# A change to a kernel

A Trainium2 kernel in raw Bass. Each change is traced through the code before it is run; then its result is given, and at the end why.

## The inputs

The reference program's inputs, by name, type and shape:

~~~text
x: float32 [2, 1024, 256]
ctx_1024: float32 [2, 77, 256]
mask_Bx1xS2_bk0: bool [2, 1, 77]
mask_BxSxS2_ik0: int32 [2, 1024, 77]
g_xattn: float32 [2]
g_ffn: float32 [2]
L0_xattn_W_out: float32 [256, 256]
L0_xattn_scale: float32 []
L0_xattn_log_C: float32 []
L0_ffn_router_w: float32 [8, 256]
L0_ffn_w1: float32 [256, 3072]
L0_ffn_w2: float32 [3072, 256]
L1_xattn_W_kv: float32 [256, 512]
L1_xattn_b_kv: float32 [512]
L1_xattn_W_q: float32 [256, 256]
L1_xattn_b_q: float32 [256]
L1_xattn_W_o: float32 [256, 256]
L1_xattn_b_o: float32 [256]
L1_ffn_U1: float32 [256, 64]
L1_ffn_V1: float32 [64, 1024]
L1_ffn_b1: float32 [1024]
L1_ffn_U2: float32 [1024, 64]
L1_ffn_V2: float32 [64, 256]
L1_ffn_b2: float32 [256]
~~~

## The kernel

This version passes the check below. Parts that the changes do not touch are left out, as marked.

~~~python
from contextlib import ExitStack
import numpy as np
import concourse.bass as bass
from concourse import mybir
F32 = mybir.dt.float32
F32R = mybir.dt.float32r
BF16 = mybir.dt.bfloat16
I32 = mybir.dt.int32
U32 = mybir.dt.uint32
U8 = mybir.dt.uint8
ALU = mybir.AluOpType
ACT = mybir.ActivationFunctionType
AX = mybir.AxisListType
P = 128
B, S, E = 2, 1024, 256
# ... lines 16 to 25 left out
T = 512
NT = T // P
NB = S // T
BL = B * NB
KE = E // P
# ... lines 31 to 33 left out
UNITS = sum(WIDTHS) // UW
UC = UW // P
UNIT = 2 * (KE + UC) * UW
ZERO = 2 * KE * UW
# ... lines 38 to 45 left out
RANK = 64
NF = 1024 // P
# ... lines 48 to 52 left out
INNER, LOW1, LOW2, ROWS_OUT = ((0, 1), (5, 6)), 2, 3, 7
# ... lines 54 to 59 left out
K_BASE, K_FULL, K_PART, K_LOWER, K_UNITS, K_MORE, K_P, K_ROW, K_PAIR, K_END = (
    int(n) for n in np.cumsum([0, NX, EXPERT_TILES, EXPERT_TILES, (NX + 1) * NX, 2 * NX, 4 * NX, 1, 1, 2]))
C_EYE, C_SAME2, C_SAME8, C_HEAD, C_RANK, C_SUM2, C_SUM8, C_SPREAD, C_MINUS, C_KEY, C_TRI, C_END = (
    int(n) for n in np.cumsum([0, P, 32, P, HG, HG, 32 + HG - 2, 32, T, G * MINUS, ROWS, P]))
# ... lines 64 to 75 left out
def inner_set(m):
    return 0 if m < 3 else m % 2
def rows_of(c):
    return P if c < PAIRS else RL
def flamingo(nc, x, ctx_rows, ctx_t, mask0, mask1, gates, logc, scale0, w_out_t, router_t, w1, w2, wk, wv, bk, bv,
             wq, bq, wo, bo, u1, v1, b1, u2, v2, b2, consts, tables, xd, yd, out):
    stack = ExitStack()
    with stack:
# ... lines 84 to 90 left out
        def over(name, start, at, shape, dt=F32):
            return nc.alloc_sbuf_tensor_at(name, shape, dt, offset=start + 4 * int(at))
# ... lines 93 to 95 left out
        sum2, sum8, spread_head = cst[:, C_SUM2:C_SUM8], cst[:, C_SUM8:C_SPREAD], cst[:, C_SPREAD:C_MINUS]
        minus_head = sb("minus_head", [P, G, MINUS], F32R)
        rows_of_key = sb("rows_of_key", [KEYS, ROWS], BF16)
        ident_b = sb("ident_b", [P, P], BF16)
        minus_half, eps_sb = sb("minus_half", [P, NT]), sb("eps_sb", [P, NT])
        tab = sb("tab", [P, K_END])
        tri, ones = sb("tri", [P, P], BF16), sb("ones", [P, P], BF16)
        base, full_tiles, part_tiles = tab[:, K_BASE:K_FULL], tab[:, K_FULL:K_PART], tab[:, K_PART:K_LOWER]
        lower = tab[:, K_LOWER:K_UNITS].rearrange("p (a b) -> p a b", b=NX)
        unit_step = tab[:, K_UNITS:K_MORE].rearrange("p (n e) -> p n e", n=2)
        more_step = tab[:, K_MORE:K_P].rearrange("p (n e) -> p n e", n=2)
        number, row_of_tile, pair_head = tab[:, K_P:K_ROW], tab[:, K_ROW:K_PAIR], tab[:, K_PAIR:K_END]
        big, big_at = home("big", [P, ZERO + UNITS * UNIT], F32R)
        unit_parts = big[:, ZERO:].rearrange("p (u w a n) -> p u w a n", u=UNITS, w=2, a=2)
        unit_raw = over("unit_raw", big_at, ZERO, [P, UNITS * UNIT]) \
            .rearrange("p (u w a n) -> p u w a n", u=UNITS, w=2, a=2)
        zeros = sb("zeros", [P, E])
        rt_raw = sb("rt_raw", [P, KE, NX])
        w_out_sb = sb("w_out_sb", [P, KE, E])
        wo_sb = wq_raw = w_out_sb
        xr, xr_at = home("xr", [P, KE, T])
        wqh, wql = (over(f"wq{n}", xr_at, n * KE * E, [P, KE, E], F32R) for n in range(2))
        at_late = ZERO + LAST_UNIT * UNIT
        keys_parts, keys_at = home("keys_parts", [P, 2, 2 * B, G, KEYS], F32R)
        kh, kl = keys_parts[:, 0], keys_parts[:, 1]
        vd, vd_at = home("vd", [P, 2 * B, 2, E])
        first_q, first_q_at = home("first_q", [P, 2, G, T], F32R)
        early_x = [over("early_x0", big_at, at_late, [P, 2, KE, T], F32R),
                   over("early_x1", first_q_at, 0, [P, 2, KE, T], F32R)]
        z_late = over("z_late", big_at, 0, [P, NB * NT, 2, E])
        at_x = 2 * NB * NT * E
        first_x = [over("first_x0", vd_at, 0, [P, KE, T], F32R), over("first_x1", keys_at, 0, [P, KE, T], F32R)]
        late_x = over("late_x", big_at, at_x, [P, BL - 1, 2, KE, T], F32R)
# ... lines 129 to 139 stand in the diff
        u2_sb, v2_sb = over("u2_sb", big_at, ends[4], [P, NF, RANK]), over("v2_sb", big_at, ends[5], [P, E])
        late_max = over("late_max", big_at, ends[6], [P, 2, T], F32R)
        b2_rows = over("b2_rows", big_at, ends[7], [P, E])
        bk_sb, bq_sb, b1_sb = sb("bk_sb", [P, G]), sb("bq_sb", [P, G]), sb("b1_sb", [P, NF])
        bo_rows = sb("bo_rows", [P, E])
        gate_raw, gate = sb("gate_raw", [P, 4]), sb("gate", [P, 4])
        cap, scale_raw, scale_q = sb("cap", [P, 3]), sb("scale_raw", [P, 1]), sb("scale_q", [P, 1])
        cT = sb("cT", [P, B, KE, KEYS])
        wk_sb, wv_sb = (over(f"w{n}_sb", first_q_at, c * KE * E, [P, KE, E]) for c, n in enumerate("kv"))
        bv_rows = over("bv_rows", first_q_at, 2 * KE * E, [P, E])
        ctx_wide = over("ctx_wide", first_q_at, 2 * KE * E + E, [P, KE, P + RL])
        mask0_sb = sb("mask0_sb", [P, B, 2], U8)
        ebias = sb("ebias", [P, B, 2])
        mbias = sb("mbias", [P, BL * NT, KEYS], BF16)
        mbT = sb("mbT", [KEYS, B * S], BF16)
        kdh, kdl = sb("kdh", [P, B, G, MINUS], F32R), sb("kdl", [P, B, G, MINUS], F32R)
        xs = sb("xs", [P, BL * NT, E])
        xn, xn_at = home("xn", [P, 4, NT, E])
        z_ring = over("z_ring", xn_at, NT * E, [P, RING, 2, E])
        bstat, mv = sb("bstat", [P, NT, 6]), sb("mv", [P, NT, 2])
        veps, rstd = sb("veps", [P, NT]), sb("rstd", [P, NT])
        work, work_at = home("work", [P, CG, T])
        pr, gl = work[:], work[:, 0:4, :]
        xg = over("xg", work_at, 0, [P, 4, E])
        xt = over("xt", work_at, 4 * E, [P, 2, 2, KE, P], F32R)
        ur = over("ur", work_at, 8 * E, [P, 2, T])
        ht = over("ht", work_at, 8 * E + 2 * T, [P, 2, 2, T], F32R)
        at_mask = ZERO + 8 * UNIT
        mask1_sb = over("mask1_sb", big_at, at_mask, [P, BL * NT, KEYS], I32)
        wide = over("wide", big_at, ZERO + 9 * UNIT, [P, G * MINUS + ROWS + P])
        minus_raw, key_raw = wide[:, 0:G * MINUS], wide[0:KEYS, G * MINUS:G * MINUS + ROWS]
        tri_raw = wide[:, G * MINUS + ROWS:G * MINUS + ROWS + P]
        at, at_at = home("at", [P, G, T])
        inv_sb = sb("inv_sb", [P, P])
        qq = at
        yo = over("yo", at_at, 0, [P, 3, E])
        mxs = sb("mxs", [P, NT, PAIRS, 2, H])
        mx, mxl = sb("mx", [P, NT, H]), sb("mxl", [P, NT, H])
        AT = BL * NT
        odd_sb, one = sb("odd", [P, AT, NX]), sb("one", [P, 2, AT, NX])
# ... lines 180 to 192 left out
        first_max = over("first_max", wide_at, 0, [P, T], F32R)
        bank = stack.enter_context(nc.psum_tensor("bank", [P, 8, 512], F32))
# ... lines 195 to 215 left out
        v1_loaded, v1_split, u1_split = sem("v1_loaded"), sem("v1_split"), sem("u1_split")
# ... lines 217 to 225 left out
        wo_loaded, late_loaded = sem("wo_loaded"), sem("late_loaded")
# ... lines 227 to 255 left out
        low1, low1_high, low1_low = sem("low1"), sem("low1_high"), sem("low1_low")
# ... lines 257 to 266 left out
        order = {key: n for n, key in enumerate(turns)}
        halves = [key for key in turns if key[0] != 1]
        low_order = {key: n for n, key in enumerate(halves)}
# ... lines 270 to 276 left out
        norm_at = {key: n for n, key in enumerate(norms)}
        slot = {(s, i): 0 if s % 2 == 0 else 1 + i % 3 if s == 1 else 1 for s, i in norms}
        bias_at = {key: n + 1 for n, key in enumerate(key for key in norms if key[0] >= 2)}
        def spread_keys(engine, b, l, g):
            for dst, src in ((kdh, kh), (kdl, kl)):
                k = src[:, l, g, 0:KM].bitcast(F32).unsqueeze(2).to_broadcast([P, KM, 2])
                engine.tensor_tensor(dst[:, b, g, 0:P].rearrange("p (k h) -> p k h", h=2), k,
# ... lines 284 to 286 left out
                engine.tensor_tensor(dst[:, b, g, P:MINUS].rearrange("p (k h) -> p k h", h=HG),
# ... lines 288 to 295 left out
        def _(sp):
# ... lines 297 to 305 left out
            parts = [(b, part, k0, n, heads) for b in range(B) for part, (k0, n, heads) in
                     enumerate(((0, KM, 2), (KM, KL, HG)))]
# ... lines 308 to 322 left out
            for dst, src in ((bq_sb, bq), (b1_sb, b1)):
                sp.dma_start(dst[:], src).then_inc(mask1_loaded, 16)
# ... lines 325 to 346 left out
                if j >= TILES:
                    return
                if j >= 4:
                    sp.wait_ge(rows_turned, j - 3)
                if j == FIRST:
                    sp.wait_ge(more_tabled, 1)
                    sp.wait_ge(dump_cleared, 16)
                    for i in range(BL // 2, BL):
                        sp.wait_ge(scattered[i], 16 * 2 * NT)
                    sp.wait_ge(pads_done, 16 * NX)
                table, k = (tile_first, j) if j < FIRST else (tile_more, j - FIRST)
                row = sp.value_load(table[k:k + 1, 0:1], min_val=0, max_val=DUMP)
                sp.dma_start(xg[:, j % 4, :], xd[bass.ds(row, P), :]).then_inc(rows_loaded[j % 4], 16)
            sp.wait_ge(summed[0], G * BL)
            sp.wait_ge(tabled, 1)
            for i in range(BL // 2):
                sp.wait_ge(scattered[i], 16 * 2 * NT)
            for j in range(4):
                load_rows(j)
            sp.wait_ge(projected[0], NT // 2 * BL)
            sp.dma_start(wq_raw[:], wq.rearrange("(k p) n -> p k n", p=P)).then_inc(wq_loaded, 16)
            for j in range(TILES):
                load_rows(j + 4)
                sp.wait_ge(taken, j + 1)
                sp.dma_start(yd[j * P:(j + 1) * P, :], yo[:, j % 3, :]).then_inc(rows_stored[j % 3], 16)
                if j == 1:
                    sp.wait_ge(padded, 1)
                for e in range(NX)[3 * (j - 1):3 * j] if j else ():
                    row = sp.value_load(pad_row[0:1, e:e + 1], min_val=0, max_val=DUMP - P)
                    sp.dma_start(xd[bass.ds(row, P), :], zeros[:]).then_inc(pads_done, 16)
                if j == 14:
                    sp.wait_ge(wq_split, 2)
# ... lines 379 to 385 stand in the diff
                sp.dma_start(v2_sb[half * RANK:(half + 1) * RANK, :], v2).then_inc(late_loaded, 16)
            sp.dma_start(b2_rows[:], b2.partition_broadcast(P)).then_inc(late_loaded, 16)
            for n in range(2 * BL):
                tiles = slice(n * NT // 2, (n + 1) * NT // 2)
                sp.wait_ge(res_done, tiles.stop)
                sp.dma_start(ov[:, tiles, :], xs[:, tiles, :]).then_inc(stored, 16)
            sp.wait_ge(stored, 16 * 2 * BL)
        @block.tensor
        def _(pe):
            def split3(o, ah, al, bh, bl, first, last):
                pe.matmul(o, ah, bl, start=first, stop=False, skip_group_check=True)
                pe.matmul(o, al, bh, start=False, stop=False, skip_group_check=True)
                return pe.matmul(o, ah, bh, start=False, stop=last, skip_group_check=True)
            def turn(s, i, k):
                if (s, i) not in order:
                    return
                pe.wait_ge(xn_done, NT * (norm_at[s, i] + 1))
                if (s, i, k) == (1, BL - 1, 1):
                    pe.wait_ge(odds, BL - 1)
                elif (s, i, k) == (1, BL - 2, 1):
                    pe.wait_ge(capped, 2 * G * BL)
                elif (s, i, k) == (2, 1, 1):
                    pe.wait_ge(restmax, G)
                elif (s, i, k) != (0, 0, 1) and k:
                    pe.wait_ge(*((turned_high, KE * order[s, i] + 1) if s == 1 else (turned_low, low_count(s, i, 0))))
                elif k == 0 and order[s, i]:
                    p, q = turns[order[s, i] - 1]
                    pe.wait_ge(*((turned_high, KE * order[s, i]) if p == 1 else (turned_low, low_count(p, q, 1))))
                if (s, i, k) == (2, 0, 0):
                    pe.wait_ge(odds, BL)
                if k == 0 and s == 1 and 0 < i < BL - 1:
                    pe.wait_ge(odds, i)
                if (s, i, k) == (0, BL - 1, 0):
# ... lines 419 to 439 left out
            def quad(a, i, g):
# ... lines 441 to 443 left out
                if a == 1:
                    pe.wait_ge(max_ready, i + 1)
                    pe.wait_ge(rowmax, PAIRS * min(G * (i + 1) + g, G * BL))
                    for c in range(PAIRS):
                        pe.matmul(bank[:, QUAD[c], :], rows_of_key[:, c * P:(c + 1) * P], mbT[:, i * T:(i + 1) * T],
                                  start=True, stop=False, skip_group_check=True)
                qth, qtl = xT(0, i) if a == 0 else q_parts(i)
                for term, (k, q) in enumerate(((kdh, qtl), (kdl, qth), (kdh, qth))):
                    for c in range(PAIRS):
                        rs = slice(32 * c, 32 * c + 32)
                        ins = pe.matmul(bank[:, QUAD[c], :], k[rs, b, g, 0:P], q[rs, g, :],
                                        start=(a == 0 and term == 0), stop=(a == 0 and term == 2),
                                        skip_group_check=True)
                if a == 1:
                    for c in range(PAIRS):
                        rs = slice(32 * c, 32 * c + 32)
                        ins = pe.matmul(bank[:, QUAD[c], :], minus_head[rs, g, 0:P], max_of(i)[rs, :],
                                        start=False, stop=True, skip_group_check=True)
                ins.then_inc(scored[a], 1)
            def last_keys(a, i, g):
# ... lines 464 to 466 left out
                s, ks = bank[0:RL, LAST_KEYS, :], slice(P, MINUS)
# ... lines 468 to 470 left out
                else:
# ... lines 472 to 474 left out
                    pe.matmul(s, rows_of_key[:, PAIRS * P:ROWS], mbT[:, i * T:(i + 1) * T], start=True, stop=False,
# ... lines 476 to 481 left out
            def weigh(a, i, g):
# ... lines 483 to 494 left out
                for c in range(PAIRS):
                    ps = slice(32 * c, 32 * c + 32)
# ... lines 497 to 552 left out
            def prepare_values(b):
# ... lines 554 to 559 left out
                for part, r in enumerate((P, RL)):
# ... lines 561 to 647 left out
            def queries(i, g):
# ... lines 649 to 657 left out
                for k in range(KE):
                    gs = slice(g * P, (g + 1) * P)
# ... lines 660 to 673 left out
            def first_row_scores(g, half):
                if (g, half) == (0, 0):
# ... lines 676 to 680 left out
                else:
                    pe.wait_ge(rowmax, PAIRS * g + 2 * half)
# ... lines 683 to 686 left out
                for t in range(NT):
                    for n in range(2):
                        c = 2 * half + n
                        rs = slice(32 * c, 32 * c + 32)
                        ins = pe.matmul(bank[:, FIRST_MAX[n], t * P:(t + 1) * P],
                                        q_parts(0)[0][rs, g, t * P:(t + 1) * P], kdh[rs, 0, g, 0:P],
                                        start=False, stop=(t == NT - 1), skip_group_check=True)
                ins.then_inc(rowscores, 1)
                if half:
                    row_rest(0, g)
            def row_scores(i, g):
# ... lines 698 to 708 left out
                for t in range(NT):
                    for c in range(PAIRS):
                        rs = slice(32 * c, 32 * c + 32)
                        ins = pe.matmul(bank[:, QUAD[c], t * P:(t + 1) * P], q_parts(i)[0][rs, g, t * P:(t + 1) * P],
                                        kdh[rs, b, g, 0:P], start=False, stop=(t == NT - 1), skip_group_check=True)
# ... lines 714 to 765 left out
            def first_product(j):
# ... lines 767 to 777 left out
                for k in range(KE):
                    for term, (part, x_part) in enumerate(((0, xl), (1, xh), (0, xh))):
                        for n in range(2):
                            w = big[:, bass.ds(held[j][n] + (part * KE + k) * UW, UW)]
                            ins = pe.matmul(bank[:, HID[j % 2], n * UW:(n + 1) * UW], x_part[:, k, :], w,
                                            start=(k == term == n == 0), stop=(k == KE - 1 and term == 2),
                                            skip_group_check=True)
                ins.then_inc(hidden, 1)
            def turn_hidden(j):
# ... lines 787 to 793 left out
                for c in range(2 * UC):
                    cs = slice(c * P, (c + 1) * P)
                    ins = pe.transpose(bank[:, HT, cs], ur[:, j % 2, cs], ident)
                ins.then_inc(hidden_turned, 1)
            def second_product(j):
# ... lines 799 to 802 left out
                for c in range(2 * UC):
                    n, cs = c // UC, slice(c * P, (c + 1) * P)
                    for term, (part, h_part) in enumerate(((0, hl), (1, hh), (0, hh))):
                        w = big[:, bass.ds(held[j][n] + ZERO + (part * UC + c % UC) * UW, UW)]
                        ins = pe.matmul(bank[:, YT, 0:E], h_part[:, cs], w, start=(c == term == 0),
                                        stop=(c == 2 * UC - 1 and term == 2), skip_group_check=True)
                ins.then_inc(down, 1)
                del held[j]
            def low_rank_in(i):
                if i >= BL:
                    return
                xT_ready(3, i)
                if i:
                    pe.wait_ge(low1_low, i)
                for k in range(KE):
                    ins = split3(bank[:, LOW1, :], u1h[:, k].rearrange("p a n -> p (a n)"),
                                 u1l[:, k].rearrange("p a n -> p (a n)"),
                                 xT(3, i)[0][:, k, :], xT(3, i)[1][:, k, :], k == 0, k == KE - 1)
                ins.then_inc(low1, 1)
            def low_rank_out(i, half):
                if i < 0:
                    return
                if half:
                    pe.wait_ge(res_done, NT * i + NT // 2)
                else:
                    pe.wait_ge(low2_copied, i + 1)
                    if i:
                        pe.wait_ge(res_done, NT * i)
                    else:
                        pe.wait_ge(added[1], NT * BL)
                for t in range(half * NT // 2, (half + 1) * NT // 2):
                    ins = pe.matmul(bank[:, ROWS_OUT, (t % 2) * E:(t % 2 + 1) * E], qq[:, i % 2, t * P:(t + 1) * P],
                                    v2_sb[:], start=True, stop=True)
                ins.then_inc(ffn_done, 1)
            def inner_pair(m):
                i, n = divmod(m, NF // 2)
                same = [j for j in range(m) if inner_set(j) == inner_set(m)]
                if same:
                    pe.wait_ge(gelu_done, 2 * same[-1] + 2)
# ... lines 842 to 854 stand in the diff
                if n == 0 and i:
                    pe.wait_ge(low2_copied, i)
                pe.wait_ge(gelu_done, 2 * m + 2)
                for j in range(2):
                    rs = slice(RANK * j, RANK * j + RANK)
                    ins = pe.matmul(bank[rs, LOW2, :], u2_sb[:, 2 * n + j, :], gl[:, 2 * (n % 2) + j, :],
                                    start=(n == 0), stop=(n == NF // 2 - 1), skip_group_check=True)
                ins.then_inc(low2, 1)
            def low_rank():
                for m in range(NF // 2 * BL + 1):
                    i, n = divmod(m, NF // 2)
                    if i < BL:
                        inner_pair(m)
                    if m == 0:
                        spread(1, BL - 1, 1)
                    else:
                        outer_pair(m - 1)
                    if m == 1:
                        project(1, BL - 1)
                    if n == 1:
                        low_rank_out(i - 1, 0)
                    elif n == 2:
                        low_rank_out(i - 1, 1)
                        low_rank_in(i + 1)
                    if i == 1 and n >= 2:
                        turn(3, BL - 1, n - 2)
            pe.wait_ge(consts_loaded, 16)
            turn(0, 0, 0)
            turn(0, 0, 1)
            attend0()
            turn_rows(0)
            rank(BL - 2)
# ... lines 887 to 898 left out
            for j in range(TILES):
                first_product(j + 2)
                turn_rows(j + 3)
                turn_hidden(j + 1)
                if j == TILES - 1:
                    turn_max(0)
                second_product(j)
                if j == 0:
                    rank(BL - 1)
                elif j in (FIRST - 1, FIRST):
                    prepare_mask(j - FIRST + 1)
                elif j == TILES - 11:
                    turn(2, 0, 0)
                elif j == TILES - 10:
                    turn(2, 0, 1)
                elif j == TILES - 9:
                    queries(0, 0)
                elif j == TILES - 8:
                    queries(0, 1)
                elif j == TILES - 7:
                    first_row_scores(0, 0)
                elif j == TILES - 6:
                    first_row_scores(0, 1)
                elif j == TILES - 5:
                    first_row_scores(1, 0)
                elif j == TILES - 4:
                    first_row_scores(1, 1)
                elif j == TILES - 3:
                    turn(2, 1, 0)
                elif j == TILES - 2:
                    turn(2, 1, 1)
            attend1()
            pe.wait_ge(u1_split, 2)
# ... lines 932 to 938 stand in the diff
        @block.scalar
        def _(act):
            def turned_high_copy(s, i, k):
                if (s, i) not in order:
                    return
                n = KE * order[s, i] + k
                act.wait_ge(turned, n + 1)
                if s == 1:
                    if i:
                        act.wait_ge(routed, i)
                    dst = xr[:, k, :]
                else:
                    dst = xT(s, i)[0][:, k, :]
                nc.scalar.activation(dst, bank[:, turned_bank(s, i, k), :], ACT.Copy).then_inc(turned_high, 1)
            def chunks(g, part):
                n = NC * g
                return (P, slice(0, PAIRS), slice(n, n + PAIRS)) if part == 0 else \
                    (RL, slice(LAST_KEYS, LAST_KEYS + 1), slice(n + PAIRS, n + NC))
            def cap_scores(h, part):
                if h >= G * BL:
                    return
                i, g = divmod(h, G)
                r, banks, rows = chunks(g, part)
                act.wait_ge(scored[0], 2 * h + 1 + part)
                if i:
                    act.wait_ge(summed[0], h - G + 1)
                nc.scalar.activation(pr[0:r, rows, :], bank[0:r, banks, :], ACT.Tanh,
                                     scale=scale_q[0:r, :]).then_inc(capped, 1)
            def exponent(a, h, part):
                i, g = divmod(h, G)
                r, banks, rows = chunks(g, part)
                if a == 0:
                    act.wait_ge(capped, 2 * h + 1 + part)
# ... lines 972 to 979 left out
            def copy_weighed(a, i, g):
# ... lines 981 to 988 left out
                nc.scalar.activation(at[:, g, :], bank[:, OUT, :], ACT.Copy).then_inc(weighed_copied[a], 1)
# ... lines 990 to 995 left out
            def copy_max(i):
                act.wait_ge(max_turned, i + 1)
                nc.scalar.activation(max_of(i), bank[:, max_bank(i), :], ACT.Copy).then_inc(max_ready, 1)
# ... lines 999 to 1004 left out
            def widen(b):
# ... lines 1006 to 1009 left out
                nc.scalar.activation(ctx_wide[:, :, 0:P].rearrange("p k (n h) -> p k n h", h=2),
                                     cT[:, b, :, 0:KM].unsqueeze(3).to_broadcast([P, KE, KM, 2]),
                                     ACT.Copy).then_inc(keys_split, 1)
                nc.scalar.activation(ctx_wide[:, :, P:P + RL].rearrange("p k (n h) -> p k n h", h=HG),
                                     cT[:, b, :, KM:KEYS].unsqueeze(3).to_broadcast([P, KE, KL, HG]),
                                     ACT.Copy).then_inc(keys_split, 1)
            def layer1_keys_high():
                act.wait_ge(kv_done, B)
                for b in range(B):
                    for g in range(G):
                        nc.scalar.activation(kh[:, B + b, g, :], new_keys(b, g), ACT.Identity,
                                             bias=bk_sb[:, g:g + 1]).then_inc(keys_high, 1)
            def unit_high_part(u):
                act.wait_ge(unit_loaded[u], 32)
                nc.scalar.activation(unit_parts[:, u, :, 0], unit_raw[:, u, :, 1], ACT.Copy).then_inc(unit_high, 1)
            def rows_high_part(j):
                if j >= TILES:
                    return
                act.wait_ge(rows_turned, j + 1)
                nc.scalar.activation(xt[:, j % 2, 0].rearrange("p k n -> p (k n)"),
                                     bank[:, XT, 0:E], ACT.Copy).then_inc(rows_high, 1)
            def rectify(j):
                if j >= TILES:
                    return
                act.wait_ge(hidden, j + 1)
                nc.scalar.activation(ur[:, j % 2, :], bank[:, HID[j % 2], :], ACT.Relu).then_inc(rectified, 1)
            def hidden_high(j):
                if j >= TILES:
                    return
                act.wait_ge(hidden_turned, j + 1)
                nc.scalar.activation(ht[:, j % 2, 0, :], bank[:, HT, :], ACT.Copy).then_inc(high, 1)
            def take(j):
                act.wait_ge(down, j + 1)
                if j >= 3:
                    act.wait_ge(rows_stored[j % 3], 16 * (j // 3))
                nc.scalar.activation(yo[:, j % 3, :], bank[:, YT, 0:E], ACT.Copy).then_inc(taken, 1)
            def low_rank_high(i):
# ... lines 1047 to 1053 stand in the diff
            act.dma_start(scale_raw[:], scale0.partition_broadcast(P)).then_inc(gates_loaded, 16)
            act.wait_ge(gates_loaded, 48)
            nc.scalar.activation(gate[:], gate_raw[:], ACT.Tanh).then_inc(gates_ready, 1)
            nc.scalar.activation(cap[:, 1:2], cap[:, 0:1], ACT.Exp).then_inc(gates_ready, 1)
            act.wait_ge(gates_ready, 2)
            nc.scalar.mul(cap[:, 2:3], cap[:, 1:2], -1.0).then_inc(gates_ready, 1)
            nc.scalar.mul(scale_q[:], scale_raw[:], DH ** -0.5).then_inc(gates_ready, 1)
            turned_high_copy(0, 0, 0)
            turned_high_copy(0, 0, 1)
            act.wait_ge(gates_ready, 4)
            act.wait_ge(chain, 1)
            for h in range(G * BL):
                i, g = divmod(h, G)
                cap_scores(h, 0)
                cap_scores(h, 1)
                if g == 0 and i >= 2:
                    turned_high_copy(1, i - 2, 1)
                if h:
                    copy_weighed(0, *divmod(h - 1, G))
                if h == 1:
                    turned_high_copy(0, 1, 1)
                exponent(0, h, 0)
                if g == 0 and i:
                    if i < BL - 1:
                        route_odds(i - 2)
                    turned_high_copy(0, i + 1, 0)
                exponent(0, h, 1)
                if h == G * (BL - 1):
                    route_odds(i - 2)
                if h == 0:
                    turned_high_copy(0, 1, 0)
                for u in UNITS_AT.get(h, ()):
                    unit_high_part(u)
# ... lines 1087 to 1144 left out
            for i in range(BL):
                for n in range(NF):
                    m = NF * i + n
# ... lines 1148 to 1150 left out
                    nc.scalar.activation(gl[:, n % 4, :], bank[:, INNER[inner_set(m // 2)][m % 2], :],
# ... lines 1152 to 1160 left out
        def _(pool):
# ... lines 1162 to 1183 left out
            def split_unit(u):
                for n in range(4):
                    part = n // 2, slice(n % 2 * UW, (n % 2 + 1) * UW)
# ... lines 1187 to 1190 left out
                    nc.gpsimd.tensor_tensor(lo, raw, hi.bitcast(F32), ALU.subtract).then_inc(unit_low, 1)
# ... lines 1192 to 1242 left out
            nc.gpsimd.tensor_tensor(wql[:], wq_raw[:], wqh[:].bitcast(F32), ALU.subtract).then_inc(wq_split, 1)
# ... lines 1244 to 1247 left out
                pool.wait_ge(rows_stored[n], 16 * len(range(n, EARLY, 3)))
            for t in range(RING):
                gather(t)
            rsqrt(2, 0)
            for t in range(RING, NB * NT):
                pool.wait_ge(mixed, 2 * (t - t % 2 - RING + 2))
                gather(t)
            pool.wait_ge(pool_ready, 3)
            rsqrt(2, 1)
            add_bias(2, 0)
            pool.wait_ge(back_ready, 2)
            for n in range(3):
                pool.wait_ge(rows_stored[n], 16 * len(range(n, TILES, 3)))
            for t in range(NB * NT, NB * NT + NT):
                gather(t)
            add_bias(2, 1)
            for t in range(NB * NT + NT, BL * NT - 2):
                gather(t)
            rsqrt(2, 2)
            for t in range(BL * NT - 2, BL * NT):
                gather(t)
            for key in norms[norm_at[2, 2]:]:
                if key != (2, 2):
                    rsqrt(*key)
                if key == (3, 0):
                    pool.wait_ge(pool_ready, 4)
                add_bias(*key)
                if key == (2, 2):
                    pool.wait_ge(late_loaded, 16 * 7)
                    nc.gpsimd.tensor_scalar(b2_rows[:], b2_rows[:], gate[:, 3:4], None, ALU.mult).then_inc(pool_ready, 1)
                    nc.gpsimd.tensor_copy(u1h[:], u1_twice).then_inc(u1_split, 1)
                    pool.wait_ge(u1_split, 1)
# ... lines 1280 to 1286 stand in the diff
            chained = [0]
            def link(ins):
                chained[0] += 1
                ins.then_inc(chain, 1)
                dve.wait_ge(chain, chained[0])
            def norm(s, i):
                if (s, i) in norm_at:
                    norm_moments(s, i)
                    normalise_rows(s, i)
            def norm_moments(s, i):
                if (s, i) not in norm_at:
                    return
                n = norm_at[s, i]
                if s == 0:
                    dve.wait_ge(x_loaded[i], 16)
                elif s == 2:
                    dve.wait_ge(mixed, 2 * NT * (i + 1))
                else:
                    dve.wait_ge(added[s // 2], NT * (i + 1))
                if n:
                    dve.wait_ge(aggr, NT * n)
                    dve.wait_ge(rstd_done, n)
                for t in range(NT):
                    v.bn_stats(bstat[:, t, :], xs[:, i * NT + t, :]).then_inc(stat, 1)
                dve.wait_ge(stat, NT * (n + 1))
                if n:
                    dve.wait_ge(xn_done, NT * n)
                for t in range(NT):
                    v.bn_aggr(mv[:, t, :], bstat[:, t, :]).then_inc(aggr, 1)
            def normalise_rows(s, i):
                if (s, i) not in norm_at:
                    return
                n = norm_at[s, i]
# ... lines 1320 to 1326 left out
                for t in range(NT):
                    v.tensor_scalar(xn[:, slot[s, i], t, :], xs[:, i * NT + t, :], mv[:, t, 0:1], rstd[:, t:t + 1],
                                    ALU.subtract, ALU.mult).then_inc(xn_done, 1)
            def turned_low_part(s, i, k):
# ... lines 1331 to 1337 left out
                v.tensor_tensor(xl[:, k, :], bank[:, turned_bank(s, i, k), :], xh[:, k, :].bitcast(F32),
                                ALU.subtract).then_inc(turned_low, 1)
# ... lines 1340 to 1362 left out
            def per_block(i):
                tiles = slice(i * NT, (i + 1) * NT)
# ... lines 1365 to 1396 left out
            def place_tokens(i):
# ... lines 1398 to 1403 left out
                for c, which in enumerate((one1, one2)):
# ... lines 1405 to 1409 left out
            def tiles_up_to(dst, counts, limits):
# ... lines 1411 to 1413 left out
                link(v.tensor_reduce(dst, full, AX.X, ALU.add))
            def sums_below(dst, lengths):
                sums = wide_tab[:, 0:(NX + 1) * NX].rearrange("p (a b) -> p a b", b=NX)
                link(v.tensor_tensor(sums, lower, lengths.unsqueeze(1).to_broadcast([P, NX + 1, NX]), ALU.mult))
                link(v.tensor_reduce(dst, sums, AX.X, ALU.add))
            def tile_table(table, segments, ends_of, row_step, unit_steps, first_row, done):
                reached, stepped = (wide_tab[:, n * 2 * NX:n * 2 * NX + segments] for n in range(2))
                link(v.tensor_scalar(reached, ends_of, number, None, ALU.is_le))
                for n, by in enumerate((row_step, unit_steps[:, 0], unit_steps[:, 1])):
# ... lines 1423 to 1428 left out
            def plan_first():
                link(v.tensor_tensor(count[:], carry[:, (BL // 2) % 2], base, ALU.subtract))
# ... lines 1431 to 1435 left out
            def plan_second():
# ... lines 1437 to 1440 left out
                link(v.tensor_tensor(length[:, 0:NX], some[:], taken_first[:], ALU.subtract))
# ... lines 1442 to 1447 left out
            def plan_third():
                link(v.tensor_tensor(count[:], carry[:, BL % 2], base, ALU.subtract))
                tiles_up_to(every[:], count[:], part_tiles)
                link(v.tensor_tensor(length[:, NX:], every[:], some[:], ALU.subtract))
# ... lines 1452 to 1454 left out
            def plan_last_table():
                link(v.scalar_tensor_tensor(out=step[:], in0=length[:], scalar=float(-P), in1=rows_more[:, 1:],
                                            op0=ALU.mult, op1=ALU.add))
                link(v.tensor_tensor(step[:], step[:], rows_more[:, 0:2 * NX], ALU.subtract))
                tile_table(tile_more, 2 * NX, starts_more[:, 1:], step[:], more_step, rows_more[:, 0:1], more_tabled)
            def shifts_back():
                link(v.scalar_tensor_tensor(out=apart[:, 0], in0=starts[:, 0:NX], scalar=float(-P), in1=base,
                                            op0=ALU.mult, op1=ALU.add))
                for n in range(2):
                    part = slice(n * NX, (n + 1) * NX)
# ... lines 1465 to 1467 left out
                for n in (2, 1):
                    link(v.tensor_tensor(apart[:, n], apart[:, n], apart[:, n - 1], ALU.subtract))
            def find_back(n):
                half = AT // 2
                tiles = slice(n * half, (n + 1) * half)
                far = wide_tab[:, 0:2 * half * NX].rearrange("p (c t e) -> p c t e", c=2, e=NX)
                at_sum = 2 * half * NX
                near, past, edge = (wide_tab[:, at_sum + m * 2 * half:at_sum + (m + 1) * 2 * half]
# ... lines 1476 to 1478 left out
                for dst, by in ((near, apart[:, 0]), (past, apart[:, n + 1]),
                                (edge, rows_more[:, n * NX:(n + 1) * NX])):
                    for c in range(2):
                        link(v.tensor_tensor(far[:, c], one[:, c, tiles],
                                             by.unsqueeze(1).to_broadcast([P, half, NX]), ALU.mult))
                    link(v.tensor_reduce(dst, far, AX.X, ALU.add))
# ... lines 1485 to 1487 left out
                v.tensor_tensor(back_u[:, :, tiles], place[:, :, tiles], near, ALU.subtract).then_inc(back_ready, 1)
            def rows_low_part(j):
# ... lines 1490 to 1493 left out
                v.tensor_tensor(lo, bank[:, XT, 0:E], hi.bitcast(F32),
                                ALU.subtract).then_inc(rows_low, 1)
# ... lines 1496 to 1500 left out
            def hidden_low(j):
# ... lines 1502 to 1504 left out
                v.tensor_tensor(ht[:, j % 2, 1, :], bank[:, HT, :], ht[:, j % 2, 0, :].bitcast(F32),
                                ALU.subtract).then_inc(low, 1)
# ... lines 1507 to 1516 left out
            def queries_low(i, g):
# ... lines 1518 to 1521 left out
                v.scalar_tensor_tensor(out=lo[:, g, :], in0=bank[:, TURN, :], scalar=bq_sb[:, g:g + 1],
                                       in1=hi[:, g, :].bitcast(F32), op0=ALU.add,
                                       op1=ALU.subtract).then_inc(q_low, 1)
# ... lines 1525 to 1527 left out
                                AX.X, ALU.max).then_inc(rowmax, 1)
            def first_row_max(g, half):
                dve.wait_ge(rowscores, 2 * g + half + 1)
                for n in range(2):
                    max_of_pair(g, 2 * half + n, FIRST_MAX[n])
                if half:
                    max_of_rest(0, g)
            def row_max(i, g):
                if i >= BL:
                    return
                if g == 0:
                    dve.wait_ge(split_max, 2 * i)
                dve.wait_ge(rowscores, G * (i + 1) + g + 1)
                for c in range(PAIRS):
                    max_of_pair(g, c, QUAD[c])
                max_of_rest(i, g)
            def max_of_rest(i, g):
                dve.wait_ge(rowrest, G * i + g + 1)
                v.tensor_reduce(mxl[:, :, g * HG:(g + 1) * HG],
                                bank[:, LAST_KEYS, 0:NT * RL].rearrange("p (t k h) -> p t h k", t=NT, h=HG),
                                AX.X, ALU.max).then_inc(restmax, 1)
            def whole_max(i):
                if i >= BL:
                    return
                dve.wait_ge(rowmax, G * PAIRS * (i + 1))
                dve.wait_ge(restmax, G * (i + 1))
                link(v.tensor_tensor(mx[:], mx[:], mxl[:], ALU.max))
                if i:
                    dve.wait_ge(max_turned, i)
                wide = mx[:].unsqueeze(2).to_broadcast([P, NT, PAIRS, H])
                v.tensor_copy(mxs[:, :, :, 0, :].bitcast(F32R), wide).then_inc(split_max, 1)
                dve.wait_ge(split_max, 2 * i + 1)
                v.tensor_tensor(mxs[:, :, :, 1, :], wide, mxs[:, :, :, 0, :], ALU.subtract).then_inc(split_max, 1)
# ... lines 1561 to 1568 stand in the diff
                    return
                dve.wait_ge(biased, NT * bias_at[3, i])
                for t in range(NT):
                    dve.wait_ge(ffn_done, NT // 2 * i + t // 2 + 1)
                    row = xs[:, i * NT + t, :]
                    v.scalar_tensor_tensor(out=row, in0=bank[:, ROWS_OUT, (t % 2) * E:(t % 2 + 1) * E], scalar=gate[:, 3:4], in1=row,
                                           op0=ALU.mult, op1=ALU.add).then_inc(res_done, 1)
            def layer1_keys_low():
                dve.wait_ge(keys_loaded, 32)
                dve.wait_ge(keys_high, G * B)
                for b in range(B):
                    for g in range(G):
                        ins = v.scalar_tensor_tensor(out=kl[:, B + b, g, :], in0=new_keys(b, g), scalar=bk_sb[:, g:g + 1],
                                                     in1=kh[:, B + b, g, :].bitcast(F32), op0=ALU.add, op1=ALU.subtract)
                    ins.then_inc(kv_copied, 1)
            def layer1_values(b):
                dve.wait_ge(values_loaded, 32)
                dve.wait_ge(kv_done, B + b + 1)
                values = bank[:, (TURN, LAST_KEYS)[b], :]
                link(v.tensor_tensor(vd[:, B + b, 0, :], values[:, 0:E], bv_rows[:], ALU.add))
                v.tensor_tensor(vd[0:RL, B + b, 1, :], values[0:RL, E:2 * E], bv_rows[0:RL],
                                ALU.add).then_inc(kv_copied, 1)
            def mask_copied(b):
                dve.wait_ge(kv_done, 2 * B + b + 1)
                v.tensor_copy(mbT[:, b * S:(b + 1) * S], bank[0:KEYS, (TURN, LAST_KEYS)[b], :].bitcast(BF16)).then_inc(kv_copied, 1)
            def layer1_mask():
                dve.wait_ge(mask1_loaded, 16 * 8)
                v.tensor_copy(ident_b[:], ident).then_inc(ready, 1)
                v.tensor_copy(rows_of_key[:], key_raw).then_inc(ready, 1)
                v.tensor_copy(minus_head[:].rearrange("p g n -> p (g n)"), minus_raw).then_inc(ready, 1)
                v.tensor_copy(tri[:], tri_raw).then_inc(ready, 1)
                v.tensor_scalar(mbias[:], mask1_sb[:], 0.0, MASKED, ALU.is_equal, ALU.mult).then_inc(ready, 1)
# ... lines 1601 to 1614 left out
            v.tensor_tensor(kl[:, 0:B], cT[:], kh[:, 0:B].bitcast(F32), ALU.subtract).then_inc(keys_act, 1)
# ... lines 1616 to 1680 left out
            for j in range(TILES):
# ... lines 1682 to 1696 left out
                elif j == FIRST + 2:
                    gate_weights(slice(0, AT), gw[:, 0], gw[:, 1])
# ... lines 1699 to 1781 left out
            for i in range(BL + 1):
                if i:
                    dve.wait_ge(low2, NF // 2 * i)
# ... lines 1785 to 1792 left out
def kernel(**inputs):
# ... lines 1794 to 1817 left out
        at = C_MINUS + g * MINUS
# ... lines 1819 to 1829 left out
    first = _np.cumsum([0] + [width // UW for width in WIDTHS[:-1]])
# ... lines 1831 to 1837 left out
    named = {
# ... lines 1839 to 1846 left out
        "w_out_t": a["L0_xattn_W_out"].T,
        "router_t": a["L0_ffn_router_w"].T,
# ... lines 1849 to 1852 left out
        "bk": b_kv[:, :DH].reshape(G, P).T,
        "bv": b_kv[:, DH:].reshape(E),
        "wq": a["L1_xattn_W_q"],
        "bq": a["L1_xattn_b_q"].reshape(G, P).T,
# ... lines 1857 to 1859 left out
        "v1": a["L1_ffn_V1"],
        "b1": a["L1_ffn_b1"].reshape(NF, P).T,
# ... lines 1862 to 1874 left out
        args.append(nc.dram_tensor(name, (rows, E), F32, kind="Internal").ap())
# ... lines 1876 to 1879 left out
~~~

## The check

Each version is built for the chip and then run in the instruction-level simulator with its race detector on. The run must end, and the outputs must be finite and agree with the reference within bounds. A version can fail by a data race, a semaphore race, a deadlock, NaN or inf, wrong values, a read of memory that it has not written, or a refusal by the build. The simulator fills memory that was never written with NaN and refuses most reads of bytes that still belong to an earlier tile.

## Change 1, to the kernel above

~~~diff
--- before.py
+++ after.py
@@ -129,11 +129,13 @@
         at_q = at_x + (BL - 1) * 2 * KE * T
         odd_q = over("odd_q", big_at, at_q, [P, 2, G, T], F32R)
         low_parts = over("low_parts", big_at, at_q + 2 * G * T, [P, 2, 2, T], F32R)
-        ph, pl = low_parts[:, 0], low_parts[:, 1]
+        ranks_high, ranks_both = low_parts[:, 0], low_parts[:, 1]
         at_v = at_q + 4 * G * T
-        v1h, v1l = (over(f"v1_{n}", big_at, at_v + n * NF // 2 * P, [P, NF // 2, P], F32R) for n in range(2))
-        ends = np.cumsum([at_v + NF * P, NF // 2 * P, KE * RANK, KE * 2 * RANK, KE * 2 * RANK, NF * RANK, E, 2 * T, E])
-        v1_raw = over("v1_raw", big_at, ends[0], [P, NF // 2, P])
+        v1h = over("v1_0", big_at, at_v, [P, NF, P], F32R)
+        v1l = over("v1_1", big_at, at_v + NF * P, [P, NF // 2, P], F32R)
+        ends = np.cumsum([at_v + NF * P + NF // 2 * P, NF * P, KE * RANK, KE * 2 * RANK, KE * 2 * RANK, NF * RANK, E, 2 * T, E])
+        v1_raw = over("v1_raw", big_at, ends[0], [P, NF, P])
+        v1_of_half = v1_raw[:].rearrange("p (m h) n -> p h m n", h=2)
         u1_raw = over("u1_raw", big_at, ends[1], [P, KE, RANK])
         u1_twice = u1_raw[:].unsqueeze(2).to_broadcast([P, KE, 2, RANK])
         u1h, u1l = (over(f"u1_{n}", big_at, ends[2 + n], [P, KE, 2, RANK], F32R) for n in range(2))
@@ -379,7 +381,7 @@
                     sp.dma_start(wo_sb[:], wo.rearrange("(k p) n -> p k n", p=P)).then_inc(wo_loaded, 16)
             for half in range(2):
                 sp.dma_start(v1_raw[half * RANK:(half + 1) * RANK],
-                             v1.rearrange("r (m h n) -> h r m n", h=2, n=P)[half]).then_inc(late_loaded, 16)
+                             v1.rearrange("r (m n) -> r m n", n=P)).then_inc(late_loaded, 16)
             sp.dma_start(u1_raw[:], u1.rearrange("(k p) n -> p k n", p=P)).then_inc(late_loaded, 16)
             sp.dma_start(u2_sb[:], u2.rearrange("(k p) n -> p k n", p=P)).then_inc(late_loaded, 16)
             for half in range(2):
@@ -842,13 +844,15 @@
                 if inner_set(m) and m == 3:
                     pe.wait_ge(added[1], NT * BL)
                 if n == 0:
-                    pe.wait_ge(low1_high, i + 1)
+                    pe.wait_ge(low1_high, 2 * (i + 1))
                     pe.wait_ge(low1_low, i + 1)
-                for term, (w, p) in enumerate(((v1h, pl), (v1l, ph), (v1h, ph))):
-                    for j in range(2):
-                        rs = slice(RANK * j, RANK * (j + 1))
-                        ins = pe.matmul(bank[:, INNER[inner_set(m)][j], :], w[rs, n, :], p[rs, i % 2, :],
-                                        start=(term == 0), stop=(term == 2))
+                for j in range(2):
+                    pe.matmul(bank[:, INNER[inner_set(m)][j], :], v1h[:, 2 * n + j, :], ranks_both[:, i % 2, :],
+                              start=True, stop=False)
+                for j in range(2):
+                    rs = slice(RANK * j, RANK * (j + 1))
+                    ins = pe.matmul(bank[:, INNER[inner_set(m)][j], :], v1l[rs, n, :],
+                                    (ranks_both, ranks_high)[j][rs, i % 2, :], start=False, stop=True)
                 ins.then_inc(inner, 1)
             def outer_pair(m):
                 i, n = divmod(m, NF // 2)
@@ -932,7 +936,7 @@
             pe.wait_ge(prob[1], 2 * G * BL - 1)
             low_rank_in(0)
             weigh(1, BL - 1, 1)
-            pe.wait_ge(v1_split, 2)
+            pe.wait_ge(v1_split, 3)
             low_rank()
             low_rank_out(BL - 1, 0)
             low_rank_out(BL - 1, 1)
@@ -1047,7 +1051,8 @@
                 if i >= BL:
                     return
                 act.wait_ge(low1, i + 1)
-                nc.scalar.activation(ph[:, i % 2, :], bank[:, LOW1, :], ACT.Copy).then_inc(low1_high, 1)
+                for dst, rs in ((ranks_high, slice(RANK, P)), (ranks_both, slice(0, RANK))):
+                    nc.scalar.activation(dst[rs, i % 2, :], bank[rs, LOW1, :], ACT.Copy).then_inc(low1_high, 1)
             act.wait_ge(x_loaded[0], 16)
             act.dma_start(gate_raw[:], gates.partition_broadcast(P)).then_inc(gates_loaded, 16)
             act.dma_start(cap[:, 0:1], logc.partition_broadcast(P)).then_inc(gates_loaded, 16)
@@ -1280,7 +1285,11 @@
                     nc.gpsimd.tensor_tensor(u1l[:], u1_twice, u1h[:].bitcast(F32), ALU.subtract).then_inc(u1_split, 1)
                     nc.gpsimd.tensor_copy(v1h[:], v1_raw[:]).then_inc(v1_split, 1)
                     pool.wait_ge(v1_split, 1)
-                    nc.gpsimd.tensor_tensor(v1l[:], v1_raw[:], v1h[:].bitcast(F32), ALU.subtract).then_inc(v1_split, 1)
+                    high_of_half = v1h[:].bitcast(F32).rearrange("p (m h) n -> p h m n", h=2)
+                    for half in range(2):
+                        rs = slice(half * RANK, (half + 1) * RANK)
+                        nc.gpsimd.tensor_tensor(v1l[rs], v1_of_half[rs, half], high_of_half[rs, half],
+                                                ALU.subtract).then_inc(v1_split, 1)
         @block.vector
         def _(dve):
             v = nc.vector
@@ -1561,8 +1570,9 @@
             def low_rank_low(i):
                 if i >= BL:
                     return
-                dve.wait_ge(low1_high, i + 1)
-                v.tensor_tensor(pl[:, i % 2, :], bank[:, LOW1, :], ph[:, i % 2, :].bitcast(F32),
+                dve.wait_ge(low1_high, 2 * i + 1)
+                rs = slice(RANK, P)
+                v.tensor_tensor(ranks_both[rs, i % 2, :], bank[rs, LOW1, :], ranks_high[rs, i % 2, :].bitcast(F32),
                                 ALU.subtract).then_inc(low1_low, 1)
             def result(i):
                 if i < 0:
~~~

### Trace

1. Hunks in diff order.
 - Layout: `ph, pl` become `ranks_high, ranks_both`. `v1h` grows to [P, NF, P], `v1l` stays [P, NF//2, P], and `v1_raw` grows to [P, NF, P]. The view `v1_of_half` is new, and everything from `ends[0]` on moves up.
 - SP: both `v1_raw` halves load the whole of `v1`.
 - PE `inner_pair`: the `low1_high` wait becomes `2 * (i + 1)`. Six K=64 matmuls become two K=128 and two K=64.
 - PE: the `v1_split` wait goes from 2 to 3.
 - ACT `low_rank_high`: two half-partition copies, two increments.
 - Pool: two half-partition subtracts into `v1l`.
 - DVE `low_rank_low`: waits for `2 * i + 1` and writes `ranks_both[64:128]`.

2. Layout. KE=2, BL=4, NT=4, NB=2, NF=8. `first_q` has a group for each 128 of E=256, so G=2.
 - `at_x` = 2·2·4·256 = 4096. `late_x` takes 3·2·2·512 = 6144, so `at_q` = 10240 and `at_v` = 10240+4096 = 14336 words.
 - `v1h` is 14336..15360, `v1l` 15360..15872, and `v1_raw` 15872..16896 (`ends[0]`..`ends[1]`, step NF*P = 1024).
 - `u1_raw` runs to 17024, `u1h` to 17280, `u1l` to 17536, `u2_sb` to 18048, `v2_sb` to 18304, `late_max` to 19328, `b2_rows` to 19584.
 - Every size matches its step, so no late buffer overlaps another.

3. Does the end stay inside `big`? `ur` holds two units in T=512 columns, so UW=256, UC=2, UNIT=2048 and ZERO=1024. `wide` starts at ZERO+9*UNIT, inside a unit by its formula, so UNITS is at least 10 and `big` at least 21504 words. 19584 fits. No allocation grows, because these are overlays.

4. Do the moved overlays hit live bytes? From `ends[1]` on the shift is 1024 words. `late_max` now lies in unit 8, and `b2_rows` reaches 128 words into unit 9.
 - The DMAs follow SP's loop, whose last trip waits `taken` = TILES. `take` follows `down`, which PE raises after the last `second_product`. All expert reads are finished by then.
 - `late_max` is written by `copy_max` for later blocks. Block 0 has `first_max`, and `turn_max(0)` is the one `turn_max` printed inside the expert loop. The lines calling the others are left out.
 - `mask1_sb` and `wide` sit in units 8 and 9; they feed `mbias` and `tri`, and `mbias` is wanted by `prepare_mask` at FIRST-1, before the tail.
 - `early_x0` is in unit LAST_UNIT, whose value is left out. Its companion `early_x1` shares `first_q` with `wk_sb`, and the name points to the period before that unit is loaded. No printed line shows it alive at the late loads.

5. DMA shapes. `v1.rearrange("r (m n) -> r m n", n=P)` gives [64, 8, 128], and `v1_raw[half*64:...]` is [64, 8, 128]. Completions: 2 (`v1`) + 1 + 1 + 2 (`v2`) + 1 (`b2`) = 7, matching Pool's `late_loaded, 16 * 7`.

6. Pool. `tensor_copy(v1h, v1_raw)` has equal shapes and raises `v1_split` to 1, which Pool awaits. `v1_of_half[rs, half]` is [64, 4, 128], chunk 2m+half, and `high_of_half[rs, half]` has the same form. `v1l[rs]` is [64, 4, 128]. All operands of each subtract start at partition 0 or 64, in SBUF. The subtracts raise the count to 2 and 3. A wait for 3 needs every increment, so no partial `v1l` passes.

7. Arithmetic. `LOW1` rows 0–63 and 64–127 both hold the 64 ranks, through `u1_twice`. `ranks_both` holds high parts below partition 64 and low parts above. `v1h[:, 2n+j, :]` holds the chunk on both halves, so K=128 gives v1h·high + v1h·low. For j=0, `v1l[0:64, n]` (chunk 2n) meets `ranks_both[0:64]`, which is high. For j=1, `v1l[64:128, n]` (chunk 2n+1) meets `ranks_high[64:128]`, also high. The same three terms are summed as before. `ranks_high[0:64]` is never written, but no printed operand reads it.

8. PSUM groups in `inner_pair`. Order: full j=0 to the first bank of the pair, full j=1 to the second, then row tile 0 to the first and row tile 64 to the second. `start=True` covers a whole bank, and the K=64 matmul accumulates on the same 512 columns. Do two row tiles meet in one bank? The two K=64 matmuls can overlap each other but use different banks. Each bank's preceding writer is a full-height matmul that occupies the same rows, and the Trainium skill's TensorE page states that matmuls start and complete in program order. `quad` already adds 32-row tiles to a bank begun with a KEYS-row matmul.

9. `low1_high`, block 0: ACT waits `low1` ≥ 1, copies rows 64–127 (count 1), then rows 0–63 (count 2). DVE waits for 1, reads `ranks_high[64:128]` and bank rows 64–127. PE's `inner_pair(0)` waits `low1_high` 2 and `low1_low` 1. Block 2: counts 5 and 6; DVE waits 5, PE 6. Block 3: 7 and 8. ACT is strict FIFO, so count 2i+1 can only mean the `ranks_high` copy of block i. No other increment meets it.

10. Does `low1_low` still protect `LOW1`? It no longer implies the second ACT copy is finished: DVE can raise it while ACT still reads bank rows 0–63. Of the two `LOW1` copy counts, `low_rank_in(i)` waits only `low1_low, i`. For block 1 this comes at m=2, after `inner_pair(0)` on PE has already waited `low1_high` 2. For block 3 it comes at m=10, after `inner_pair(8)` waited 6. So the earlier PE wait orders the overwrite after both reads.

11. Slot reuse. Block 2 rewrites slot 0. ACT waits `low1` 3, raised by `low_rank_in(2)` at m=6, after block 0's four inner pairs, and matmuls complete in order. That call also waited `low1_low` 2, so DVE's read of `ranks_high` slot 0 is over. DVE's write follows ACT's increment. Nothing is overwritten early.

12. New concurrency: ACT may read `LOW1` rows 0–63 while DVE reads rows 64–127 of the same bank. Formerly DVE waited for the only copy. The Trainium skill's PSUM page says reads against reads collide in one bank × quadrant, but that different quadrants of a bank run clean. The ranges are quadrants 0–1 and 2–3. The SBUF writes, `ranks_both` rows 0–63 and 64–127, are disjoint too.

13. Operand rules: the DVE subtract has one PSUM and one SBUF input, both from partition 64. ACT copies keep source and destination partitions equal. Matmul operands start at 0 or 64 together and are F32R-written.

14. Weighing. Counts, shapes, algebra and overlays agree. The riskiest access is the overlapped reading of `LOW1`: its split at partition 64 separates the two readers, and `pe.wait_ge(low1_high, 2 * (i + 1))` closes the overwrite. The remaining doubt is a detector that treats a bank as one unit, or an unseen overlay user. The forecast is a pass.

Verdict before the run: it passes the check (chance of passing: 82 in 100).

### Result

The version failed with a data race.

~~~text
RaceCondition: Serialization hazard (Pool instruction with Q7 core 4 reading SBUF partitions 64-79 then Pool instruction with Q7 core 0 reading SBUF partitions 64-79): the earlier instruction completes at semaphore $225 >= 32 and engine Pool has only waited for $225 >= 0 when the current instruction issues; two Q7 cores both reading, or both writing, the same 16 SBUF partitions at the same time can corrupt data and hang the Pool engine (seen on trn2 hardware). Make the Pool engine wait for the earlier instruction's completion before it issues the current one.
Earlier instruction:
I-9750 :  PL DMACopy out=[dt.float32@z_late_54_set+2304:[[4096, 128], [1, 256]]] in=[dt.float32@rows_out_set:[[256, 4992], [1, 256]], dt.uint32@back_u_set+28:[[32, 128], [1, 1]], R[Pool_last_index_9748]] queue=qPoolDynamic mode=Copy oob_is_err=True cce_op=AluOpType.bypass single_packet=False ant_dge_precooked=False  update:S[z_loaded12]+=16
Current instruction:
I-9788 :  PL TensorTensor out=[dt.float32r@v1_1_61_set+32768:[[512, 64], [1, 512]]] in=[dt.float32@v1_raw_62_set+65664:[[1024, 64], [256, 4], [1, 128]], dt.float32@v1_0_60_set+65664:[[1024, 64], [256, 4], [1, 128]]] op=AluOpType.subtract  update:S[v1_split]++1
~~~

## Trying a fix

The message pairs a gather with the second `v1l` subtract. `I-9750` gathers tile 12 (`back_u` column 16+12) and its core 4 reads partitions 64-79; it completes at `z_loaded12` >= 32, for which Pool has waited only to 0. `I-9788` is the new subtract with `rs` = 64..128. Cores are counted from the operand's start partition, so core 0 takes 64-79 while the gather may still be reading there. The wait on `v1_split` covers the copy, not the gather. The `rs` slice set this off; the old full-height subtract kept each core on its own partitions. A wait would have to cover tiles 12-15, plus another after the subtract for later full-height work. One full-height subtract over all chunks, in place on `v1_raw`, needs neither; PE then picks chunk 2n+j.

~~~diff
--- before.py
+++ after.py
@@ -133,8 +133,7 @@
         at_v = at_q + 4 * G * T
         v1h = over("v1_0", big_at, at_v, [P, NF, P], F32R)
-        v1l = over("v1_1", big_at, at_v + NF * P, [P, NF // 2, P], F32R)
-        ends = np.cumsum([at_v + NF * P + NF // 2 * P, NF * P, KE * RANK, KE * 2 * RANK, KE * 2 * RANK, NF * RANK, E, 2 * T, E])
+        ends = np.cumsum([at_v + NF * P, NF * P, KE * RANK, KE * 2 * RANK, KE * 2 * RANK, NF * RANK, E, 2 * T, E])
+        v1l = over("v1_1", big_at, ends[0], [P, NF, P], F32R)
         v1_raw = over("v1_raw", big_at, ends[0], [P, NF, P])
-        v1_of_half = v1_raw[:].rearrange("p (m h) n -> p h m n", h=2)
         u1_raw = over("u1_raw", big_at, ends[1], [P, KE, RANK])
         u1_twice = u1_raw[:].unsqueeze(2).to_broadcast([P, KE, 2, RANK])
@@ -852,5 +851,5 @@
                 for j in range(2):
                     rs = slice(RANK * j, RANK * (j + 1))
-                    ins = pe.matmul(bank[:, INNER[inner_set(m)][j], :], v1l[rs, n, :],
+                    ins = pe.matmul(bank[:, INNER[inner_set(m)][j], :], v1l[rs, 2 * n + j, :],
                                     (ranks_both, ranks_high)[j][rs, i % 2, :], start=False, stop=True)
                 ins.then_inc(inner, 1)
@@ -937,5 +936,5 @@
             low_rank_in(0)
             weigh(1, BL - 1, 1)
-            pe.wait_ge(v1_split, 3)
+            pe.wait_ge(v1_split, 2)
             low_rank()
             low_rank_out(BL - 1, 0)
@@ -1286,9 +1285,5 @@
                     nc.gpsimd.tensor_copy(v1h[:], v1_raw[:]).then_inc(v1_split, 1)
                     pool.wait_ge(v1_split, 1)
-                    high_of_half = v1h[:].bitcast(F32).rearrange("p (m h) n -> p h m n", h=2)
-                    for half in range(2):
-                        rs = slice(half * RANK, (half + 1) * RANK)
-                        nc.gpsimd.tensor_tensor(v1l[rs], v1_of_half[rs, half], high_of_half[rs, half],
-                                                ALU.subtract).then_inc(v1_split, 1)
+                    nc.gpsimd.tensor_tensor(v1l[:], v1_raw[:], v1h[:].bitcast(F32), ALU.subtract).then_inc(v1_split, 1)
         @block.vector
         def _(dve):
~~~

The subtract again starts at partition 0 on all 128 partitions, so its cores match those of the gathers and of later Pool work. The copy has finished before `v1_raw` is overwritten, and each element is written where it was read. The late buffers end at word 19072, below the former 19584. `v1_split` totals 2, as PE now waits. Remaining doubts are the split `LOW1` reads, the mixed-height matmuls and unseen overlay users. A pass is likely. Chance of passing: 85 in 100.

The patched version passed the check.

The run confirms that one full-height subtract removes the reported pair and that the in-place `v1l` passes; the patched version was not run on a chip. It cures the fault without an added wait and keeps the new matmul scheme. It gives up the half-width `v1l`, computing on each half of the partitions four chunks that PE never reads there, and the raw copy of V1. That a wait would have to cover "tiles 12-15" rests on left-out lines and was not tested. No other printed place needs mending.

## Why change 1 failed

The deciding rule is a settled fact about Pool that the message applies: the Q7 cores of a compute instruction are counted from its operand's start partition. Before the change, the subtract started at partition 0, so its cores kept the partitions that they have in other full-height work, and no wait on the gathers was needed for that.

The hazard is real on trn2. Whether this pair overlaps on a chip is unclear: the Trainium skill's GPSIMD page says a core starts its next instruction after its share of the last, and Pool awaited the intervening copy.

The trace in hindsight. Step 6 fell short by what it left out. Its sentence "All operands of each subtract start at partition 0 or 64, in SBUF." is true, but the step treated the start of 64 as an ordinary legal operand, then checked only the `v1_split` counts. Step 13 again asked only about legality, and step 14 named the `LOW1` reads as the riskiest access.

No step looked at Pool's neighbours. The printed Pool code showed them: `gather(t)` up to `BL * NT` is issued earlier on Pool, and from the gather of tile 12 down to the subtracts the printed waits that Pool passes are on `late_loaded`, `u1_split` and `v1_split`, none on a gather's completion; the `pool_ready` wait in that loop belongs to key `(3, 0)`, which comes after `(2, 2)`. The body of `gather` is left out, so its index read is first plain in the message.

Step 10 leaves block 2 out of its account; there `low_rank_in(2)` at m=6 follows `inner_pair(4)`, which waited `low1_high` 4, so its conclusion stands. The layout and count figures recount correctly, and the patched version passed with the split `LOW1` reads unchanged.

To carry over. When a change splits a Pool instruction by partitions or moves its start, count its Q7 cores from the new start. List the Pool instructions before and after it, Pool-issued DMAs with SBUF index operands included, in which another core touches those partitions. In each such pair in which both cores read, or both write, those partitions, check that Pool awaits the completion of the earlier one before it issues the later one.
